# A change to a kernel

A Trainium2 kernel in Tile for eight cores. Each change is traced through the code before it is run; then its result is given, and at the end why.

## The inputs

From the reference program:

~~~python
kernel_name = 'mk_adj_ffn_d1_adj_r2_cd444f'
~~~

The reference program's inputs, by name, type and shape, before any split over the cores:

~~~text
x: bfloat16 [128, 128, 128]
adj: bfloat16 [128, 128, 128]
L0_gnn_W: bfloat16 [128, 128]
L0_gnn_b: bfloat16 [128]
L0_gnn_alpha: bfloat16 [1]
L0_ffn_gamma: bfloat16 [128]
L0_ffn_beta: bfloat16 [128]
L0_ffn_Wr: bfloat16 [128, 8]
L0_ffn_br: bfloat16 [8]
L0_ffn_W1: bfloat16 [8, 128, 256]
L0_ffn_b1: bfloat16 [8, 256]
L0_ffn_W2: bfloat16 [8, 256, 128]
L0_ffn_b2: bfloat16 [8, 128]
~~~

## The kernel

This version passes the check below.

~~~python
from contextlib import ExitStack
from concourse import bass, mybir
from concourse.kernels.custom_comms.operand import get_peer_info
from concourse.libnrt import PhysicalAddress, logical_to_physical_core_id
F32 = mybir.dt.float32
BF16 = mybir.dt.bfloat16
ALU = mybir.AluOpType
ACTF = mybir.ActivationFunctionType
ENG = mybir.EngineType
N_CORES = 8
NB = 16
P = 128
E = 8
NU = 2 * E
LN_EPS = 1e-5
FFN_EPS = 1e-5
ALPHA_MIN = 1e-10
GROUPS = ((0, 2), (2, 4), (6, 4), (10, 4), (14, 2))
LOADS = ("a0", "x0", "al", "a1", "x1", "w", "gam", "p0", "wr", "w1", "br", "a2", "x2", "w2", "b2", "p1", "p2",
         "a3", "x3", "p3", "a4", "x4", "p4")
NG = len(GROUPS)
T_FIRST = 12.0
STEP = {2: 0.45, 4: 0.68}
SLACK, HOP = 1.5, 0.2
PE_WARM = 15.5
HELP = 2
EARLY = (10.0, 3.0, 3.0, 3.0, 3.0)
WB_EARLY = (2.0, 2.0, 2.0, 2.0, 2.0)
HOLD = (-1.69, 0.39, -1.06, -6.26)
NUDGE = ()
FORCE = {}
IDLE = (6.0, 23.6)
SLOTS = {"s": 3, "h": 3, "y": 2, "hg": 20, "hw": 10}
LAT = {"pe": 0.2, "act": 0.19, "dve": 0.17, "pool": 0.1, "sp": 1.95, "ext": 0.0}
SAME = {"pe": 0.0, "act": 0.06, "dve": 0.13, "pool": 0.1, "sp": 0.0}
def input_shard_spec():
    chip = ("core_a", "core_b", "hbm")
    return {"x": (chip, None, None), "adj": (chip, None, None)}
class Task:
    def __init__(self, engs, fn, deps=(), due=None, alloc=None, free=(), at=0.0, lag=0.0):
        self.engs = engs
        self.fn, self.deps, self.due = fn, [d for d in deps if d is not None], due
        self.alloc, self.free, self.at, self.lag = alloc, free, at, lag
        self.eng = self.end = None
        self.succ = []
def plan(tasks, idle_pe):
    for t in tasks:
        for d in t.deps:
            d.succ.append(t)
    idle_from, idle_to = IDLE
    seen = {}
    def due(t):
        if t in seen:
            return seen[t]
        best = t.due if t.due is not None else 1e9
        for u in t.succ:
            cost = min(u.engs.values())
            best = min(best, due(u) - SLACK * (cost + HOP))
        seen[t] = best
        return best
    for t in tasks:
        due(t)
    for i, t in enumerate(tasks):
        seen[t] = (round(10 * seen[t]) + (NUDGE[i] if NUDGE else 0)) / 10.0
        if i in FORCE:
            t.engs = dict([list(t.engs.items())[FORCE[i] - 1]])
    left = {t: len(t.deps) for t in tasks}
    pend = [t for t in tasks if not t.deps]
    slots = dict(SLOTS)
    freed = []
    busy = {"pe": 0.0, "act": 2.5, "dve": 0.0, "pool": 3.6, "sp": 0.0}
    order, now = [], 0.0
    n_left = len(tasks)
    def ready_at(t, eng):
        r = t.at
        for d in t.deps:
            r = max(r, d.end + (SAME[eng] if d.eng == eng else LAT[d.eng]) + t.lag)
        return r
    def holds_up(t, eng):
        d = t.engs[eng]
        for u in pend:
            if u is not t and next(iter(u.engs)) == eng and seen[u] < seen[t] - HOLD[2]:
                r = ready_at(u, eng)
                if now < r < now + min(HOLD[0] * d, HOLD[1]) and seen[u] < r + HOLD[3]:
                    return True
        return False
    while n_left:
        for f in [f for f in freed if f[0] <= now]:
            slots[f[1]] += 1
            freed.remove(f)
        for eng in busy:
            if busy[eng] > now:
                continue
            cand = [t for t in pend if eng in t.engs and ready_at(t, eng) <= now
                    and (t.alloc is None or slots[t.alloc] > 0)]
            if not cand:
                if eng == "pe" and idle_from <= now < idle_to and slots["y"] > 0:
                    order.append(Task({"pe": 0.107}, idle_pe))
                    order[-1].eng = "pe"
                    busy[eng] = now + 0.107
                continue
            first = [t for t in cand if next(iter(t.engs)) == eng]
            pool = first
            if not first:
                other = [t for t in cand if busy[next(iter(t.engs))] > now + 0.05]
                pool = sorted(other, key=lambda t: seen[t])[HELP:] if eng == "pool" else other
            pool = [t for t in pool if not holds_up(t, eng)]
            if not pool:
                continue
            t = min(pool, key=lambda t: seen[t])
            pend.remove(t)
            t.eng, t.end = eng, now + t.engs[eng] * (1.625 if eng == "pe" and now < PE_WARM else 1.0)
            busy[eng] = t.end
            if t.alloc:
                slots[t.alloc] -= 1
            for p in t.free:
                freed.append((t.end + 0.2, p))
            order.append(t)
            n_left -= 1
            for u in t.succ:
                left[u] -= 1
                if not left[u]:
                    pend.append(u)
        nxt = [b for b in busy.values() if b > now] + [f[0] for f in freed if f[0] > now]
        for t in pend:
            nxt += [r for r in (ready_at(t, e) for e in t.engs) if r > now]
        now = min(nxt + ([now + 0.05] if idle_from <= now < idle_to else []))
        assert now < 500.0
    return order
def kernel(tc, ins, outs):
    nc = tc.nc
    out = outs[0]
    x, adj = ins["x"], ins["adj"]
    with ExitStack() as es:
        const = es.enter_context(tc.sbuf_pool(name="const", bufs=1))
        grp = es.enter_context(tc.sbuf_pool(name="grp", bufs=1))
        hgp = es.enter_context(tc.sbuf_pool(name="hgp", bufs=SLOTS["hg"]))
        hwp = es.enter_context(tc.sbuf_pool(name="hwp", bufs=SLOTS["hw"]))
        ps_s = es.enter_context(tc.psum_pool(name="ps_s", bufs=SLOTS["s"]))
        ps_h = es.enter_context(tc.psum_pool(name="ps_h", bufs=SLOTS["h"]))
        ps_y = es.enter_context(tc.psum_pool(name="ps_y", bufs=SLOTS["y"]))
        recv = [grp.tile([P, N_CORES - 1, B // 2, 2 * P], BF16, name=f"recv{gi}") for gi, (b0, B) in enumerate(GROUPS)]
        cc = es.enter_context(tc.collective(replica_groups=[list(range(8))], shared_outs=[r[:] for r in recv], sems=NG))
        es.enter_context(tc.manual_schedule(engines={ENG.PE, ENG.Activation, ENG.DVE, ENG.Pool, ENG.SP}))
        class G:
            pass
        gs = []
        first_due = T_FIRST
        for gi, (b0, B) in enumerate(GROUPS):
            g = G()
            g.i, g.b0, g.B, g.R, g.T = gi, b0, B, B // 2, B * P
            g.due0, g.step = first_due, STEP[B]
            first_due += NU * g.step
            def t(name, shape, dt, gi=gi):
                return grp.tile(shape, dt, name=f"{name}{gi}")
            g.a = t("a", [P, B, P], BF16)
            g.x = t("x", [P, B, P], BF16)
            g.xp = t("xp", [P, g.R, 2, P], BF16)
            g.at = t("at", [P, B, P], BF16)
            g.us = t("us", [P, B, P], BF16)
            g.dg = t("dg", [P, B, P], BF16)
            g.xb = t("xb", [P, B, P], F32)
            g.hs = t("hs", [P, B, P], BF16)
            g.x1 = t("x1", [P, B, P], F32)
            g.y = t("y", [P, B, P], BF16)
            g.yT = t("yT", [P, B * P], BF16)
            g.wT8 = t("wT8", [E, B * P], BF16)
            g.wB = t("wB", [P, E, B * P], BF16)
            g.xo = t("xo", [P, g.R, 2, P], BF16)
            for n in ("adeg", "q", "var2", "rs2", "hsum", "nm", "nm2"):
                setattr(g, n, t(n, [P, B], F32))
            g.rsd = t("rsd", [P, 2 * B], F32)
            g.dcp = t("dcp", [P, 2 * B], F32)
            g.deg = t("deg", [P, 2 * B], F32)
            g.mv = t("mv", [P, B, 2], F32)
            g.mv2 = t("mv2", [P, B, 2], F32)
            g.st = t("st", [P, B, 6], F32)
            g.st2 = t("st2", [P, B, 6], F32)
            for n in ("mx", "z", "th", "mk"):
                setattr(g, n, t(n, [P, B, E], F32))
            g.wv = t("wv", [P, B, E], BF16)
            gs.append(g)
        def load_a(g, eng):
            eng.dma_start(out=g.a[:], in_=adj[g.b0:g.b0 + g.B].rearrange("b n m -> n b m"))
        def load_x(g, eng):
            eng.dma_start(out=g.x[:], in_=x[g.b0:g.b0 + g.B].rearrange("b n f -> n b f"))
        def load_xp(g, eng):
            eng.dma_start(out=g.xp[:].rearrange("p r j f -> p r (j f)"),
                          in_=x[g.b0:g.b0 + g.B].flatten().rearrange("(r q k) -> q r k", q=P, k=2 * P))
        w_raw = const.tile([P, P], BF16, name="w_raw")
        bbc = const.tile([P, P], BF16, name="bbc")
        al = const.tile([P, 1], BF16, name="al")
        gb = const.tile([P, 2], BF16, name="gb")
        wr = const.tile([P, E], BF16, name="wr")
        br = const.tile([1, E], BF16, name="br")
        b2 = const.tile([E, P], BF16, name="b2")
        b1r = const.tile([E, 2 * P], BF16, name="b1r")
        w1 = const.tile([P, E, 2 * P], BF16, name="w1")
        w2 = const.tile([P, E, 2, P], BF16, name="w2")
        def load_c(eng, out_, in_):
            eng.dma_start(out=out_, in_=in_)
        consts = {
            "al": lambda e: load_c(e, al[:], ins["L0_gnn_alpha"][:].partition_broadcast(P)),
            "w": lambda e: load_c(e, w_raw[:], ins["L0_gnn_W"][:, :]),
            "gam": lambda e: load_c(e, gb[:, 0:1], ins["L0_ffn_gamma"][:].unsqueeze(1)),
            "wr": lambda e: load_c(e, wr[:], ins["L0_ffn_Wr"][:, :]),
            "br": lambda e: load_c(e, br[:], ins["L0_ffn_br"][:].unsqueeze(0)),
            "w1": lambda e: load_c(e, w1[:], ins["L0_ffn_W1"][:, :, :].rearrange("e d h -> d e h")),
            "w2": lambda e: load_c(e, w2[:], ins["L0_ffn_W2"][:, :, :].rearrange("e (h c) d -> h e c d", c=2)),
            "b2": lambda e: load_c(e, b2[:], ins["L0_ffn_b2"][:, :]),
        }
        took = {"al": 0.06, "w": 0.37, "gam": 0.11, "wr": 0.24, "w1": 1.56, "br": 0.05, "w2": 1.56, "b2": 0.01}
        at_of, clock = {}, 1.26
        for ld in LOADS:
            eng = nc.scalar if ld == "x0" else nc.sync
            if ld in consts:
                consts[ld](eng)
                clock += took[ld]
            else:
                g = gs[int(ld[-1])]
                {"a": load_a, "x": load_x, "p": load_xp}[ld[0]](g, eng)
                clock += (0.1 if ld[0] == "p" else 0.18) * g.B + (0.14 if ld == "x0" else 0.18 if ld == "a1" else 0.0)
            at_of[ld] = clock + 0.9
        ident = const.tile([P, P], BF16, name="ident")
        nc.gpsimd.memset(ident[:], 1.0)
        nc.gpsimd.affine_select(out=ident[:], in_=ident[:], compare_op=ALU.is_equal, fill=0.0,
                                base=0, pattern=[[-1, P]], channel_multiplier=1)
        mhalf = const.tile([P, NB], F32, name="mhalf")
        nc.gpsimd.memset(mhalf[:], -0.5)
        nc.gpsimd.dma_start(out=bbc[:], in_=ins["L0_gnn_b"][:].partition_broadcast(P))
        nc.gpsimd.dma_start(out=gb[:, 1:2], in_=ins["L0_ffn_beta"][:].unsqueeze(1))
        nc.gpsimd.dma_start(out=b1r[:], in_=ins["L0_ffn_b1"][:, :])
        ones1 = const.tile([1, P], BF16, name="ones1")
        nc.vector.memset(ones1[:], 1.0)
        onec = const.tile([P, 1], BF16, name="onec")
        nc.vector.memset(onec[:], 1.0)
        warm = const.tile([P, 1], F32, name="warm")
        nc.scalar.activation(out=warm[:], in_=onec[:], func=ACTF.Gelu_apprx_tanh)
        alf = const.tile([P, 1], F32, name="alf")
        gbf = const.tile([P, 2], F32, name="gbf")
        wT = const.tile([P, P], BF16, name="wT")
        b1c = const.tile([P, E, 2], F32, name="b1c")
        tasks = []
        eng_of = {"pe": nc.tensor, "act": nc.scalar, "dve": nc.vector, "pool": nc.gpsimd, "sp": nc.sync}
        def add(engs, fn, *deps, **kw):
            t = Task(engs, fn, deps, **kw)
            tasks.append(t)
            return t
        def evac(eng, out_ap, in_ap):
            if eng is nc.scalar:
                eng.copy(out=out_ap, in_=in_ap)
            else:
                eng.tensor_copy(out=out_ap, in_=in_ap)
        V = {"dve": 0.075}
        t_alf = add(V, lambda e: e.tensor_scalar(out=alf[:], in0=al[:], scalar1=ALPHA_MIN, scalar2=None, op0=ALU.max),
                    at=at_of["al"] + 0.1)
        box = {}
        def f(e):
            box["wt"] = ps_s.tile([P, P], BF16, name="wt_ps", tag="s")
            e.transpose(box["wt"][:], w_raw[:], ident[:])
        t_wt = add({"pe": 0.066}, f, at=at_of["w"] + 0.05, alloc="s")
        t_wT = add({"act": 0.25, "dve": 0.2}, lambda e: evac(e, wT[:], box["wt"][:]), t_wt, free=("s",))
        t_gam = add({"dve": 0.075}, lambda e: e.tensor_copy(out=gbf[:], in_=gb[:]), at=at_of["gam"] + 0.1)
        def f(e):
            b1_ps = box["b1"] = ps_s.tile([P, E, 2], F32, name="b1_ps", tag="s")
            for c in range(2):
                e.matmul(b1_ps[:, :, c], lhsT=b1r[:, c::2], rhs=ident[0:E, 0:E], start=True, stop=True)
        t_b1 = add({"pe": 0.06}, f, at=at_of["w1"], alloc="s")
        t_b1c = add({"dve": 0.09}, lambda e: e.tensor_copy(out=b1c[:], in_=box["b1"][:]), t_b1, free=("s",))
        def stage1(g, ta, tx, txp):
            B, R = g.B, g.R
            k = B / 4.0
            cold = 0.066
            def f(e):
                g.at_ps = ps_s.tile([P, B, P], BF16, name="at_ps", tag="s")
                for b in range(B):
                    e.transpose(g.at_ps[:, b, :], g.a[:, b, :], ident[:])
            t_at = add({"pe": B * cold}, f, at=ta, alloc="s")
            t_ate = add({"act": 0.05 + 0.43 * k, "dve": 0.06 + 0.27 * k}, lambda e: evac(e, g.at[:], g.at_ps[:]), t_at,
                        free=("s",))
            def f(e):
                g.deg_ps = ps_s.tile([P, 2 * B], F32, name="deg_ps", tag="s")
                for b in range(B):
                    e.matmul(g.deg_ps[:, b:b + 1], lhsT=g.at[:, b, :], rhs=onec[:], start=True, stop=True)
                for b in range(B):
                    e.matmul(g.deg_ps[:, B + b:B + b + 1], lhsT=g.at[:, b - b % 2:b - b % 2 + 2, b % 2::2], rhs=onec[:],
                             start=True, stop=True)
            t_dg = add({"pe": 0.022 * 2 * B}, f, t_ate, alloc="s")
            t_dc = add({"dve": 0.085}, lambda e: e.tensor_copy(out=g.dcp[:], in_=g.deg_ps[:]), t_dg, free=("s",))
            t_deg = add(V, lambda e: e.scalar_tensor_tensor(out=g.deg[:], in0=g.dcp[:], scalar=0.0, in1=g.dcp[:],
                                                            op0=ALU.is_equal, op1=ALU.add), t_dc)
            t_bn = [add({"dve": 0.2}, lambda e, b=b: e.bn_stats(out=g.st[:, b, :], in_=g.x[:, b, :]), at=tx)
                    for b in range(B)]
            t_mv = [add(V, lambda e, b=b: e.bn_aggr(out=g.mv[:, b, :], in_=g.st[:, b, :]), t_bn[b]) for b in range(B)]
            t_ad = add({"dve": 0.13}, lambda e: e.tensor_scalar(out=g.adeg[:], in0=g.deg[:, :B], scalar1=alf[:],
                                                                scalar2=None, op0=ALU.mult), t_deg, t_alf)
            if g.i < 2:
                t_q = add(V, lambda e: e.scalar_tensor_tensor(out=g.q[:], in0=g.mv[:, :, 1], scalar=LN_EPS,
                                                              in1=g.deg[:, :B], op0=ALU.add, op1=ALU.mult), t_deg, *t_mv)
                t_rs = add({"pool": 0.34 + 0.16 * B}, lambda e: e.tensor_tensor(
                    out=g.rsd[:, :B], in0=g.q[:], in1=mhalf[:, :B], op=ALU.pow), t_q)
                t_d = add({"pool": 0.34 + 0.16 * B}, lambda e: e.tensor_tensor(
                    out=g.rsd[:, B:], in0=g.deg[:, B:], in1=mhalf[:, :B], op=ALU.pow), t_deg)
            else:
                t_q = add(V, lambda e: e.scalar_tensor_tensor(
                    out=g.deg[:, :B], in0=g.mv[:, :, 1], scalar=LN_EPS, in1=g.deg[:, :B], op0=ALU.add, op1=ALU.mult), t_ad,
                    *t_mv)
                t_rs = t_d = add({"pool": 0.34 + 0.16 * 2 * B}, lambda e: e.tensor_tensor(
                    out=g.rsd[:], in0=g.deg[:], in1=mhalf[:, :2 * B], op=ALU.pow), t_q)
            t_dia = add({"pool": 0.15 + 0.11 * B}, lambda e: e.affine_select(
                out=g.dg[:], in_=g.adeg[:].unsqueeze(2).to_broadcast([P, B, P]), compare_op=ALU.is_equal, fill=0.0, base=0,
                pattern=[[0, B], [-1, P]], channel_multiplier=1), t_ad)
            t_xb = add({"pool": 0.27 * B, "dve": 0.06 + 0.135 * B}, lambda e: e.tensor_tensor(
                out=g.xb[:], in0=g.xp[:].rearrange("p r j f -> p (r j) f"),
                in1=bbc[:].unsqueeze(1).to_broadcast([P, B, P]), op=ALU.add), at=txp)
            t_un = add(V, lambda e: e.scalar_tensor_tensor(out=g.nm[:], in0=g.mv[:, :, 0], scalar=-1.0, in1=g.rsd[:, :B],
                                                           op0=ALU.mult, op1=ALU.mult), t_rs, *t_mv)
            def norm(out_, in_, scale, bias, dve, *deps):
                def f(e):
                    if e is nc.scalar:
                        e.activation(out=out_, in_=in_, func=ACTF.Identity, scale=scale, bias=bias)
                    else:
                        e.tensor_scalar(out=out_, in0=in_, scalar1=scale, scalar2=bias, op0=ALU.mult, op1=ALU.add)
                return add({"dve": dve, "act": 0.387}, f, *deps)
            t_us = [norm(g.us[:, b, :], g.x[:, b, :], g.rsd[:, b:b + 1], g.nm[:, b:b + 1], 0.223, t_un) for b in range(B)]
            def f(e):
                g.h_ps = ps_s.tile([P, R, 2, 2, 64], F32, name="h_ps", tag="s")
                for b in range(B):
                    e.matmul(g.h_ps[:, b // 2, :, b % 2, :], lhsT=g.us[:, b, :], rhs=g.at[:, b, :].rearrange("p (m j) -> p j m", j=2),
                             start=True, stop=False)
                    e.matmul(g.h_ps[:, b // 2, :, b % 2, :], lhsT=g.us[:, b, :], rhs=g.dg[:, b, :].rearrange("p (m j) -> p j m", j=2),
                             start=False, stop=True)
            t_h = add({"pe": 2 * B * cold}, f, t_dia, t_ate, *t_us, alloc="s")
            t_hs = add({"act": 0.05 + 0.43 * k, "dve": 0.06 + 0.54 * k}, lambda e: evac(
                e, g.hs[:], g.h_ps[:].rearrange("p r j c m -> p (r j) (c m)")), t_h, free=("s",))
            def f(e):
                g.o_ps = ps_s.tile([P, B, P], F32, name="o_ps", tag="s")
                for b in range(B):
                    e.matmul(g.o_ps[:, b, :], lhsT=g.hs[:, b, :], rhs=wT[:], start=True, stop=True)
            t_o = add({"pe": B * cold}, f, t_hs, t_wT, alloc="s")
            t_x1 = [add({"dve": 0.263}, lambda e, b=b: e.scalar_tensor_tensor(
                out=g.x1[:, b, :], in0=g.o_ps[:, b, :], scalar=g.rsd[:, B + b:B + b + 1], in1=g.xb[:, b, :], op0=ALU.mult,
                op1=ALU.add), t_o, t_xb, t_d, free=("s",) if b == B - 1 else ()) for b in range(B)]
            for p, q in zip(t_x1, t_x1[1:]):
                q.deps.append(p)
            t_bn2 = [add({"dve": 0.2}, lambda e, b=b: e.bn_stats(out=g.st2[:, b, :], in_=g.x1[:, b, :]), t_x1[b])
                     for b in range(B)]
            t_mv2 = [add(V, lambda e, b=b: e.bn_aggr(out=g.mv2[:, b, :], in_=g.st2[:, b, :]), t_bn2[b]) for b in range(B)]
            t_v2 = add(V, lambda e: e.tensor_scalar(out=g.var2[:], in0=g.mv2[:, :, 1], scalar1=1.0 + FFN_EPS,
                                                    scalar2=LN_EPS * FFN_EPS, op0=ALU.mult, op1=ALU.add), *t_mv2)
            t_rs2 = add({"pool": 0.34 + 0.16 * B}, lambda e: e.tensor_tensor(out=g.rs2[:], in0=g.var2[:],
                                                                            in1=mhalf[:, :B], op=ALU.pow), t_v2)
            t_nm = add(V, lambda e: e.scalar_tensor_tensor(out=g.nm2[:], in0=g.mv2[:, :, 0], scalar=-1.0, in1=g.rs2[:],
                                                           op0=ALU.mult, op1=ALU.mult), t_rs2, *t_mv2)
            t_y = [norm(g.y[:, b, :], g.x1[:, b, :], g.rs2[:, b:b + 1], g.nm2[:, b:b + 1], 0.256, t_nm) for b in range(B)]
            def f(e):
                g.yt_ps = ps_s.tile([P, B, P], BF16, name="yt_ps", tag="s")
                for b in range(B):
                    e.transpose(g.yt_ps[:, b, :], g.y[:, b, :], ident[:])
            t_yt = add({"pe": B * cold}, f, *t_y, alloc="s")
            def f(e):
                o_, i_ = g.yT[:].rearrange("p (b n) -> p b n", b=B), g.yt_ps[:]
                if e is nc.scalar:
                    e.activation(out=o_, in_=i_, func=ACTF.Identity, scale=gbf[:, 0:1], bias=gbf[:, 1:2])
                else:
                    e.tensor_scalar(out=o_, in0=i_, scalar1=gbf[:, 0:1], scalar2=gbf[:, 1:2], op0=ALU.mult, op1=ALU.add)
            g.t_yT = add({"act": 0.28 + 0.43 * k, "dve": 0.09 + 0.54 * k}, f, t_yt, t_gam, free=("s",),
                         due=g.due0 - EARLY[g.i])
            def f(e):
                g.l_ps = ps_s.tile([P, B, E], F32, name="l_ps", tag="s")
                e.matmul(g.l_ps[:], lhsT=ones1[:], rhs=br[:].unsqueeze(1).to_broadcast([1, B, E]), start=True, stop=False,
                         skip_group_check=True)
                for b in range(B):
                    e.matmul(g.l_ps[:, b, :], lhsT=g.yT[:, b * P:(b + 1) * P], rhs=wr[:], start=False, stop=(b == B - 1),
                             skip_group_check=True)
            t_l = add({"pe": 0.025 * B + 0.025}, f, g.t_yT, at=at_of["br"], alloc="s")
            t_mx = [add(V, lambda e, b=b: e.max(out=g.mx[:, b, :], in_=g.l_ps[:, b, :]), t_l) for b in range(B)]
            t_hsum = add(V, lambda e: e.tensor_add(out=g.hsum[:], in0=g.mx[:, :, 0], in1=g.mx[:, :, 1]), *t_mx)
            t_mk = add({"dve": 0.1}, lambda e: e.tensor_tensor(
                out=g.mk[:], in0=g.l_ps[:], in1=g.mx[:, :, 1:2].to_broadcast([P, B, E]), op=ALU.is_ge), *t_mx)
            t_z = add({"dve": 0.1}, lambda e: e.scalar_tensor_tensor(
                out=g.z[:], in0=g.l_ps[:], scalar=2.0, in1=g.hsum[:].unsqueeze(2).to_broadcast([P, B, E]), op0=ALU.mult,
                op1=ALU.subtract), t_hsum, t_mk, free=("s",))
            t_th = add({"act": 0.12}, lambda e: e.activation(out=g.th[:], in_=g.z[:], func=ACTF.Tanh, scale=0.5), t_z)
            t_wv = add({"dve": 0.1}, lambda e: e.scalar_tensor_tensor(out=g.wv[:], in0=g.th[:], scalar=1.0, in1=g.mk[:],
                                                                      op0=ALU.add, op1=ALU.mult), t_th, t_mk)
            def f(e):
                g.w_ps = ps_s.tile([E, B, P], F32, name="w_ps", tag="s")
                for b in range(B):
                    e.matmul(g.w_ps[:, b, :], lhsT=g.wv[:, b, :], rhs=ident[:], start=True, stop=True)
            t_wt8 = add({"pe": B * cold}, f, t_wv, alloc="s")
            def f(e):
                o_ = g.wT8[:].rearrange("e (b n) -> e b n", b=B)
                if e is nc.scalar:
                    e.activation(out=o_, in_=g.w_ps[:], func=ACTF.Copy, scale=0.5)
                else:
                    e.tensor_scalar(out=o_, in0=g.w_ps[:], scalar1=0.5, scalar2=None, op0=ALU.mult)
            g.t_w8 = add({"act": 0.1 + 0.43 * k, "dve": 0.06 + 0.54 * k}, f, t_wt8, free=("s",))
            g.t_wB = [add({"sp": 0.55}, lambda e, i=i: e.dma_start(
                out=g.wB[:, i, :], in_=g.wT8[i:i + 1, :].unsqueeze(1).to_broadcast([1, P, g.T])), g.t_w8,
                due=g.due0 + 2 * i * g.step - 1.5 - WB_EARLY[g.i]) for i in range(E)]
        def unit(g, u, init):
            due = g.due0 + g.step * u
            k = g.T / 512.0
            o = {}
            def f(e):
                o["h"] = ps_h.tile([P, g.T], F32, name="h_ps", tag="h")
                e.matmul(o["h"][:], lhsT=w1[:, u // 2, u % 2::2], rhs=g.yT[:], start=True, stop=True)
            t_up = add({"pe": 0.265 * k}, f, g.t_yT, at=at_of["w1"], alloc="h", due=due + 0.4)
            def f(e):
                o["hg"] = hgp.tile([P, g.T], BF16, name="hg", tag="hg")
                e.activation(out=o["hg"][:], in_=o["h"][:], func=ACTF.Gelu_apprx_tanh, bias=b1c[:, u // 2, u % 2:u % 2 + 1])
            t_g = add({"act": 0.145 + 0.427 * k}, f, t_up, t_b1c, alloc="hg", free=("h",), due=due + 1.0)
            def f(e):
                o["hw"] = hwp.tile([P, g.T], BF16, name="hw", tag="hw")
                e.tensor_tensor(out=o["hw"][:], in0=o["hg"][:], in1=g.wB[:, u // 2, :], op=ALU.mult)
            t_w = add({"dve": 0.069 + 0.266 * k, "pool": 0.143 + 0.964 * k}, f, t_g, g.t_wB[u // 2], alloc="hw", free=("hg",),
                      due=due + 2.0)
            def f(e):
                g.n_down += 1
                for b in range(g.B):
                    e.matmul(g.y_ps[:, b, :], lhsT=o["hw"][:, b * P:(b + 1) * P], rhs=w2[:, u // 2, u % 2, :],
                             start=False, stop=(g.n_down == NU), skip_group_check=True)
            downs[g.i].append(add({"pe": 0.265 * k}, f, t_w, init, at=at_of["w2"], free=("hw",), due=due + 2.6))
        downs = [[] for _ in gs]
        def moe(g):
            def f(e):
                g.y_ps = ps_y.tile([P, g.B, P], F32, name="y_ps", tag="y")
                for b in range(g.B):
                    e.matmul(g.y_ps[:, b, :], lhsT=g.wT8[:, b * P:(b + 1) * P], rhs=b2[:], start=(b == 0),
                             stop=False, skip_group_check=True)
            t = add({"pe": 0.066 * g.B}, f, g.t_w8, at=at_of["b2"], alloc="y", due=g.due0 + 1.5)
            g.n_down = 0
            for u in range(NU):
                unit(g, u, t)
            t_xo = add({"dve": 0.06 + 0.135 * g.B}, lambda e: e.tensor_tensor(
                out=g.xo[:].rearrange("p r j f -> p (r j) f"), in0=g.y_ps[:], in1=g.x1[:], op=ALU.add), *downs[g.i], free=("y",),
                due=g.due0 + g.step * NU + 3)
            t_s = add({"pool": 0.3}, lambda e: send(g), t_xo, due=g.due0 + g.step * NU + 8)
            add({"sp": 0.5}, lambda e: own(g), t_xo, gs[g.i - 1].t_out if g.i == NG - 1 else None, due=g.due0 + g.step * NU + 9)
            g.t_out = add({"sp": 0.25 + 0.4 * g.R}, lambda e: drain(g), t_s, gs[g.i - 1].t_out if g.i else None,
                          lag=2.2 if g.i >= NG - 2 else 4.0, due=g.due0 + g.step * NU + 14)
        def out_view(r0, r1, g):
            v = out[r0 * NB:r1 * NB].rearrange("(k b) n f -> k b n f", b=NB)[:, g.b0:g.b0 + g.B]
            return v.rearrange("k (r c) (m j) f -> k r (c m) (j f)", c=2, j=2).rearrange("k r q z -> q k r z")
        def root_of(arm):
            rank = arm.logical % 8
            return rank, PhysicalAddress.from_phys(logical_to_physical_core_id(arm.logical - rank, arm.pa.node_id))
        def send(g):
            for arm in tc.SwitchCoreId([ENG.Pool], n=128):
                rank, root = root_of(arm)
                if rank:
                    peer = get_peer_info(arm.pa, root)
                    cc.remote_dma(recv[g.i][:, rank - 1], g.xo[:].rearrange("p r j f -> p r (j f)"),
                                  remote_sem=cc.sems[g.i], pid=peer.peer_pid,
                                  routing_id=peer.peer_routing_id, dma_engine_mask=peer.peer_dma_mask)
        def own(g):
            for arm in tc.SwitchCoreId([ENG.SP], n=128):
                if root_of(arm)[0] == 0:
                    nc.sync.dma_start(out=out_view(0, 1, g)[:, 0], in_=g.xo[:].rearrange("p r j f -> p r (j f)"))
        def drain(g):
            for arm in tc.SwitchCoreId([ENG.Pool, ENG.SP], n=128):
                rank, root = root_of(arm)
                if rank == 0:
                    total = 0
                    cc.wait_entry_barrier(synchronizes=[recv[g.i][:]])
                    for r in range(1, 8):
                        src = PhysicalAddress.from_phys(logical_to_physical_core_id(arm.logical + r, arm.pa.node_id))
                        total += bin(get_peer_info(src, root).peer_dma_mask).count("1")
                    cc.wait_inc(cc.sems[g.i], total, acquire=[recv[g.i][:]])
                    for r in range(g.R):
                        nc.sync.dma_start(out=out_view(1, 8, g)[:, :, r], in_=recv[g.i][:, :, r])
        for g in gs:
            stage1(g, *(at_of[f"{k}{g.i}"] for k in "axp"))
        for g in gs:
            moe(g)
        def spin(e):
            if "spin" not in box:
                box["spin"] = ps_y.tile([P, P], F32, name="spin_ps", tag="y")
            e.matmul(box["spin"][:], lhsT=ident[:], rhs=ident[:], start=True, stop=True)
        for t in plan(tasks, spin):
            t.fn(eng_of[t.eng])
~~~

## The check

Each version is built for the chip and then run in the instruction-level simulator with its race detector on. The run must end, and the outputs must be finite and agree with the reference within bounds. A version can fail by a data race, a semaphore race, a deadlock, NaN or inf, wrong values, a read of memory that it has not written, or a refusal by the build. The simulator fills memory that was never written with NaN and refuses most reads of bytes that still belong to an earlier tile. Tile gives a tile its slot at its first write; tiles of one tag take their slots in the order in which the code first writes them, while other ready work may be reordered; a deadlock over slots is found when the kernel is built.

## Change 1, to the kernel above

~~~diff
--- before.py
+++ after.py
@@ -16,20 +16,20 @@
 FFN_EPS = 1e-5
 ALPHA_MIN = 1e-10
 GROUPS = ((0, 2), (2, 4), (6, 4), (10, 4), (14, 2))
-LOADS = ("a0", "x0", "al", "a1", "x1", "w", "gam", "p0", "wr", "w1", "br", "a2", "x2", "w2", "b2", "p1", "p2",
-         "a3", "x3", "p3", "a4", "x4", "p4")
+LOADS = ("a0", "x0", "al", "a1", "x1", "w", "gam", "p0", "wr", "br", "a2", "x2", "w1", "p1", "a3", "x3", "w2", "b2",
+         "p2", "p3", "a4", "x4", "p4")
 NG = len(GROUPS)
 T_FIRST = 12.0
 STEP = {2: 0.45, 4: 0.68}
 SLACK, HOP = 1.5, 0.2
 PE_WARM = 15.5
-HELP = 2
+HELP = 1
 EARLY = (10.0, 3.0, 3.0, 3.0, 3.0)
 WB_EARLY = (2.0, 2.0, 2.0, 2.0, 2.0)
-HOLD = (-1.69, 0.39, -1.06, -6.26)
+HOLD = (0.43, -1.37, -4.05, -3.06)
 NUDGE = ()
 FORCE = {}
-IDLE = (6.0, 23.6)
+IDLE = (6.0, 65.2)
 SLOTS = {"s": 3, "h": 3, "y": 2, "hg": 20, "hw": 10}
 LAT = {"pe": 0.2, "act": 0.19, "dve": 0.17, "pool": 0.1, "sp": 1.95, "ext": 0.0}
 SAME = {"pe": 0.0, "act": 0.06, "dve": 0.13, "pool": 0.1, "sp": 0.0}
~~~

### Trace

1. The diff, in order.
 - `LOADS`: same names in a new order. It moves `br` before `w1`, `w1` after `x2`, and `w2`/`b2` after `x3`. It touches DMA issue order and the `at_of` estimates.
 - `HELP` 2 to 1: slices the list of tasks that Pool may take from another engine.
 - `HOLD`: four numbers read by `holds_up`.
 - `IDLE` (6.0, 23.6) to (6.0, 65.2): the window in which `plan` inserts `idle_pe` tasks, which write the `spin_ps` tile, tag "y" of `ps_y`, 2 slots.

2. `LOADS`. The old list has 23 names and so does the new one: a0–a4, x0–x4, p0–p4 and al, w, gam, wr, br, w1, w2, b2. Does any `at_of` key go missing? `w1`, `w2`, `b2`, `br` and all the group keys are present. The clock runs 1.26, a0 1.62, x0 2.12, al 2.18, a1 3.08, x1 3.80, w 4.17, gam 4.28, p0 4.48, wr 4.72, br 4.77, a2 5.49, x2 6.21, w1 7.77, p1 8.17, a3 8.89, x3 9.61, w2 11.17, b2 11.18. These loads are all traced before any task, so each reader has its writer ahead of it and Tile supplies the wait.

3. `HOLD`. The old test was `now < r < now + min(-1.69 * d, 0.39)`, a negative bound. The new one is `min(0.43 * d, -1.37)` = -1.37. Neither interval contains anything, so `holds_up` returns False in both versions.

4. `HELP`. Can Pool receive a task that reads PSUM? Pool needs `eng in t.engs`. Its shared tasks are `t_xb` (g.xp, bbc, g.xb) and `t_w` (hg, wB, hw), all SBUF. The slice only chooses among these, so operand legality holds.

5. Modelled slots. A task takes a slot only while `slots[t.alloc] > 0`, and a slot returns after the freeing task was appended to `order`. For tags s, h, hg, hw and y among the modelled tasks, each reuse is therefore emitted after its predecessor's last access. PSUM holds 3 + 3 + 2 = 8 one-bank slots: [P,4,P] fp32 is 2048 bytes, exactly one bank.

6. The spin tile. `box["spin"] = ps_y.tile(... tag="y")` runs once, and every later spin writes the same tile. `plan` checks `slots["y"] > 0` but never decrements it for spin. Really, spin holds one of the two "y" slots from its first write to its last, while the planner believes both are available to `y_ps`.

7. First trips. `y_ps` of group 0 waits for `at_of["b2"]` = 12.08. PE has little before that, so from 6.0 onward it idles and spin takes slot A. Group 0 then takes slot B. The planner's count is 1.

8. Group 1. Its init task is due no later than 12 + 16·0.45 + 1.5 = 20.7 and needs only `t_w8`. Group 0's last down is due at 12 + 15·0.45 + 2.6 = 21.35, and `t_xo` follows it. The planner sees one free y slot, so group 1's init can be placed before group 0's last down. Its first write then needs spin's slot A, since B is still held. The count becomes 0 and no spin is added until group 0's `t_xo` returns a slot.

9. Does another spin follow? After `t_xo` of group 0, at about 23 to 25 in plan time, the count is 1 again. Group 2 starts at 12 + 7.2 + 10.88 = 30.08, so its y tile comes later. In between, group 1 needs 0.53 for an up and a down on PE per step of 0.68, while ScalarE needs 0.572, so PE has gaps. The old window closed at 23.6, near where the count returns. The new one runs to 65.2, past the nominal unit end at 12 + 14.4 + 32.64 = 59.04, so spins land in these gaps.

10. The consequence. PE order is spin…, y0 init, y1 init, …, y0 downs, …, spin. The first write to y1 needs a slot. Slot A is released only after spin's last matmul, which lies later on the same manually ordered PE queue. Slot B is released after y0's remaining downs, also later on PE. Neither can come first, so a cycle results.

11. Could y1's init fall after y0's last down and escape? The same pattern must then be avoided for groups 1/2, 2/3 and 3/4, with spins still coming up to 65.2. Each init is due at due0+1.5, while the previous group's last down is due about 1.9 after due0 for B = 4. One overlap suffices. The exact plan cannot be fully run by hand, but escaping four times is unlikely.

12. Weighing. Loads, `HOLD` and `HELP` change order only. The spin tile outliving later y allocations is the fault, and it would be met at build time as a slot deadlock.

Verdict before the run: it deadlocks (chance of passing: 6 in 100).

### Result

The version deadlocked.

~~~text
concourse.bass_interp.DeadlockException: Deadlock detected!
Tile y_ps_862 (needed by I-863, InstMatmult from kernel.py::430) is waiting for a slot of tag 'y' of pool 'ps_y' (bufs=2); all of that tag's slots are held by spin_ps_392, y_ps_678.
If the tiles on a line above must be live at the same time, raise bufs= for their tag or give some of them another tag.
Core 0, ins I-864, InstMatmult from kernel.py::430 deadlocked waiting for instruction I-863, InstMatmult from kernel.py::430 to start in instruction I-864
Core 0, ins I-865, InstMatmult from kernel.py::430 deadlocked waiting for instruction I-864, InstMatmult from kernel.py::430 to start in instruction I-865
Core 0, ins I-874, InstMatmult from kernel.py::359 deadlocked waiting for instruction I-866, InstMatmult from kernel.py::430 to start in instruction I-874
Core 0, ins I-875, InstMatmult from kernel.py::359 deadlocked waiting for instruction I-874, InstMatmult from kernel.py::359 to start in instruction I-875
Core 0, ins I-876, InstMatmult from kernel.py::359 deadlocked waiting for instruction I-875, InstMatmult from kernel.py::359 to start in instruction I-876
Core 0, ins I-876, InstMatmult from kernel.py::359 deadlocked waiting for instruction I-874, InstMatmult from kernels/tile_own_f
~~~

## Trying a fix

Step 10 found this. The message fits: `y_ps_862`, first written by I-863, waits for tag 'y' (`bufs=2`), held by `spin_ps_392` and `y_ps_678`. A repair must end each spin tile at its own matmul; a tile per call does so and keeps the new `IDLE`.

~~~diff
--- before.py
+++ after.py
@@ -476,7 +476,6 @@
             moe(g)
         def spin(e):
-            if "spin" not in box:
-                box["spin"] = ps_y.tile([P, P], F32, name="spin_ps", tag="y")
-            e.matmul(box["spin"][:], lhsT=ident[:], rhs=ident[:], start=True, stop=True)
+            spin_ps = ps_y.tile([P, P], F32, name="spin_ps", tag="y")
+            e.matmul(spin_ps[:], lhsT=ident[:], rhs=ident[:], start=True, stop=True)
         for t in plan(tasks, spin):
             t.fn(eng_of[t.eng])
~~~

Each spin tile now has one access, so its slot comes free before any later `y_ps` write on PE. `plan` adds a spin only when it counts a free y slot, so at most one `y_ps` is live there, and the two slots suffice. A spin may wait for an earlier `t_xo`, which is emitted first, so no cycle forms. The risks are many more tiles and a fault in the new load or helper order that the deadlock hid. Chance of passing: 88 in 100.

The patched version passed the check.

The pass bears out the cause: with one tile per spin, both y slots suffice and the new `IDLE` stays (the patched version was not run on a chip). The patch cures the fault and adds no wait on a later instruction. It gives up the single shared spin tile, and a spin may now wait for an earlier `t_xo`. `LOADS`, `HELP` and `HOLD` were kept, but no run tested them alone. The words "A repair must end each spin tile at its own matmul" are too strict: a plan that counted the shared spin tile as one of the two y slots until its last write would also break the cycle.

## Why change 1 failed

A tile keeps its slot until its last access, and work on a manually ordered queue cannot move ahead of what stands before it. So a first write must not wait for a slot whose last access comes later on the same queue, or itself waits for work that does, as `t_xo` of the earlier group waits for that group's remaining downs. The message and the code give this rule. The kernel before the change had the same uncounted tile; its window closed at 23.6, likely before a spin could follow an allocation that needed the spin's slot.

On a chip. The build stops while the instructions are being ordered, so no program exists and nothing reaches a chip.

The trace in hindsight. The forecast was right. Steps 6 and 10 decided it. The message settles step 11's doubt about whether two `y_ps` tiles overlap while spin still holds a slot. Step 4's "The slice only chooses among these" is loose: `[HELP:]` cuts only `other`, and `t_xb` lists "pool" first, so `t_w` alone is affected. Step 12's "Loads, `HOLD` and `HELP` change order only" is false for `HOLD`: the upper bound is negative before and after, so it changes nothing. It is also false for `HELP`, which helps decide whether Pool may take a `t_w` from DVE and so can change the engine as well as the order; the new `at_of` times from `LOADS` can shift such choices too. Steps 9 and 11 estimated the plan rather than ran it. The patched version shows that the longer window was sound once each spin's tile ended at its own matmul.

To carry over. When a hand-made schedule inserts filler writes to a tile that shares a tag with modelled tiles, check that its slot is counted until its last write or given back after each filler write, or that no filler write follows an allocation that needs that slot. When the filler window is widened, check whether a filler can now follow an allocation that needs that slot.
